# A change to a kernel

A Trainium2 kernel in raw Bass. Each change is traced through the code before it is run; then its result is given, and at the end why.

## The inputs

From the reference program:

~~~python
kernel_name = 'mk_perceiver_d1_seqx_r2_53ed5f'
~~~

The reference program's inputs, by name, type and shape:

~~~text
x: float32 [8, 64, 512]
ctx_1024: float32 [8, 1601, 512]
L0_xattn_Wq: float32 [512, 512]
L0_xattn_bq: float32 [512]
L0_xattn_Wk: float32 [512, 512]
L0_xattn_bk: float32 [512]
L0_xattn_Wv: float32 [512, 512]
L0_xattn_bv: float32 [512]
L0_xattn_Wo: float32 [512, 512]
L0_xattn_bo: float32 [512]
L0_attn_Wl: float32 [512, 512]
L0_attn_Wr: float32 [512, 512]
L0_attn_att_l: float32 [1, 64]
L0_attn_att_r: float32 [1, 64]
L0_attn_Wf: float32 [512, 512]
L0_attn_ln_gamma: float32 [512]
L0_attn_ln_beta: float32 [512]
L0_ffn_router_w: float32 [8, 512]
L0_ffn_router_b: float32 [8]
L0_ffn_w1: float32 [8, 4096, 512]
L0_ffn_b1: float32 [8, 4096]
L0_ffn_w2: float32 [8, 512, 2048]
L0_ffn_b2: float32 [8, 512]
~~~

## The kernel

This version passes the check below. Parts that the changes do not touch are left out, as marked.

~~~python
import concourse.bass as bass
from concourse import mybir
from contextlib import ExitStack
F32 = mybir.dt.float32
I32 = mybir.dt.int32
U32 = mybir.dt.uint32
ALU = mybir.AluOpType
ACT = mybir.ActivationFunctionType
AX = mybir.AxisListType
P = 128
B, S, D = 8, 64, 512
KEYS = 1601
TOK = B * S
T = TOK // P
KD = D // P
JF = KEYS // P
REST = KEYS - JF * P
J = JF + 1
H, HD = 8, 64
E, FF = 8, 2048
M2 = FF // P
W = 64
CH_MAX = 2 * TOK // W + E
PAIRS = B // 2
NC = (KEYS + 511) // 512
NCOLS = [min(512, KEYS - n * 512) for n in range(NC)]
PIECES = 4
SCALE = 1.0 / float(D / 16) ** 0.5
EPS = 1e-5
LOWEST = -3.0e38
class Order:
    def __init__(self, eng, sem, base=0):
        self.eng, self.sem, self.base, self.n = eng, sem, base, 0
    def step(self, ins):
        self.n += 1
        ins.then_inc(self.sem, 1)
        return self.n
    def settle(self, n=None):
        self.eng.wait_ge(self.sem, self.base + (self.n if n is None else n))
    def link(self, ins):
        self.step(ins)
        self.settle()
def perceiver_layer(nc, x, ctx_in, ctxT_in_, wq, bq, wk, bk, wv, bv, wo, bo, wl, wr, att_l, att_r, wf, gamma, beta,
                    rw, rb, w1, b1, w2, b2, out):
    es = ExitStack()
    def sem(name):
        return es.enter_context(nc.semaphore(name))
    with es:
        NW1 = M2 * 2 * KD * P
        NW2 = M2 * D
        NARENA = 53170
        arena = es.enter_context(nc.sbuf_tensor("arena", [P, NARENA], F32))
        psum = es.enter_context(nc.psum_tensor("psum", [P, 8 * 512], F32))
        bank = [psum[:, i * 512:(i + 1) * 512] for i in range(8)]
        base_i = es.enter_context(nc.sbuf_tensor("base_i", [P, 2, E + 1], I32))
        dest_i = es.enter_context(nc.sbuf_tensor("dest_i", [P, 2, T], I32))
        rows_in = nc.dram_tensor("rows_in", [(CH_MAX + 2) * W, D], F32, kind="Internal").ap()
        rows_out = nc.dram_tensor("rows_out", [(CH_MAX + 2) * W, D], F32, kind="Internal").ap()
        def area(start, *shape):
            n = 1
            for s in shape:
                n *= s
            assert start + n <= NARENA, start + n
            v = arena[:, start:start + n]
            if len(shape) == 1:
                return v
            names = "abcd"[:len(shape)]
            return v.rearrange(f"p ({' '.join(names)}) -> p {' '.join(names)}",
                               **dict(zip(names[1:], shape[1:])))
        W1A, W2A, W1B = 0, NW1, NW1 + NW2
        w1buf = [area(W1A, PIECES, 2, KD, 512), area(W1B, PIECES, 2, KD, 512)]
        w2buf = area(W2A, M2, D)
        NT = 2 * KD * KEYS
        NCTX = J * D
# ... lines 75 to 77 left out
        def take(*shape):
            nonlocal at
            n = 1
            for d_ in shape:
                n *= d_
            at += n
            return area(at - n, *shape)
        wv_s, wo_s, wl_s, wr_s, wf_s = (take(KD, D) for _ in range(5))
        wq_s, wk_s, xnT = wl_s, wr_s, wf_s
        wvo = wv_s
        pr = take(KEYS)
        ao = take(D)
        place = take(S)
        same = take(P)
        zeros = take(P)
        qkT = take(KD, TOK)
        x2T = qkT
        assert at <= W1B + NW1, at
        at = W1B + NW1
        xres = take(T, D)
        xn = take(T, D)
        ident = take(P)
        gate = take(2, T)
        shared = at
        gamma_s, beta_s = take(D), take(D)
        qp = take(KD, P)
        qT = area(at, KD, TOK)
        hsT, h_nat, hT, att_p = take(KD, P), take(D), take(KD, P), take(D)
        fr = take(H, HD + 1)
        wide = [take(D) for _ in range(2)]
        yn = att_p
        hs_nat = wide[0]
        bo_s = wide[0]
        bv_w = wide[1].rearrange("p (k c) -> p k c", k=KD)
        aT = hT
        ones = take(P)
        below = take(P)
        bq_s, bk_s, bv_s = take(KD), take(KD), take(KD)
        iota, iota2, over, tri = take(E), take(E), take(E), take(E + 1, E)
        rb_s, rw_s = take(E), take(KD, E)
        attl_s, attr_s = take(HD), take(HD)
        stats, mv, rstd, half = take(T, 6), take(T, 2), take(T), take(1)
        bkq = take(T)
        bkq1, mx, mxr, nb, den, rec = (take(1) for _ in range(6))
        hden = take(H)
        sl, sr, slm, srx = take(H), take(H), take(H), take(2)
        lg = take(T, E)
        over_prT = at
        prT = take(J, P)
        endB = at
        at = over_prT
        mxl = wide[0][:, 0:P]
        eq, cand, lg2, rank = (take(T, E) for _ in range(4))
        hot = take(2, T, E)
        cand2 = take(2, T, E)
        both = take(T + 1, E)
        top = take(2, T)
        idx, ew, wsum = take(T), take(T), take(T)
        dst_f = take(2, T)
        chs, basef = take(E), take(2, E + 1)
        cmp8, cmp9 = take(E, E), take(E + 1, E)
        endC = at
        at = shared
        b1_s = [take(PIECES, 512) for _ in range(2)]
        cols = take(D)
        b2_s = [cols[0:W, :], take(D)[0:W, :]]
        yrow = cols[W:P, :]
        xg, landed = take(D)[0:W, :], take(D)[0:W, :]
        xgT = take(KD, W)
        glu = [xn[:, 2, :], take(512)]
        hid = [xn[:, 3, :], take(512)]
        hidT = xn[:, 0:2, :].rearrange("p u (c n) -> p u c n", c=4)
        endD = at
        assert max(endB, endC, endD) <= NARENA, (endB, endC, endD)
        got = area(W1A, 2, T, D)
        x_in = [sem(f"x_in{t}") for t in range(T)]
        wq_in, wk_in = sem("wq_in"), sem("wk_in")
        small_in = sem("small_in")
        wide_in, gb_in = sem("bo_in"), sem("gamma_beta_in")
        ctxT_in = [sem(f"ctxT_in{n}") for n in range(NC)]
        ctx_in_s = sem("ctx_in")
        wc_in = sem("wc_in")
        ident_ok, const_ok = sem("ident_ok"), sem("const_ok")
        p_order, v_order, a_order = sem("p_order"), sem("v_order"), sem("a_order")
        var_ok = [sem(f"var{n}_ok") for n in range(4)]
        rstd_ok = [sem(f"rstd{n}_ok") for n in range(4)]
        xn_ok, xb_ok = sem("xn_ok"), sem("xb_ok")
        xt_done, xnT_ok = sem("xt_done"), sem("xnT_ok")
        q_done, qT_ok = sem("q_done"), sem("qT_ok")
        qk_done, qkT_ok = sem("qk_done"), sem("qkT_ok")
        bkq_done, bkq_ok = sem("bkq_done"), sem("bkq_ok")
        qp_ok, sc_done, row_order, nb_ok, exp_ok = sem("qp_ok"), sem("sc_done"), sem("row_order"), sem("nb_ok"), sem("exp_ok")
        prt_done, prT_ok = sem("prt_done"), sem("prT_ok")
        av_done, rec_ok, ao_ok, at_done, aT_ok = sem("av_done"), sem("rec_ok"), sem("ao_ok"), sem("at_done"), sem("aT_ok")
        wvo_in, bv_ok, bvo_done, bo_ok = sem("wvo_in"), sem("bv_ok"), sem("bvo_done"), sem("bo_ok")
        wvo_done, wvo_ok, x1b_ok = sem("wvo_done"), sem("wvo_ok"), sem("x1b_ok")
        o_done, x1_ok = sem("o_done"), sem("x1_ok")
        h_ok, ht_done, hT_ok = sem("h_ok"), sem("ht_done"), sem("hT_ok")
        fl_done, fr_done, fr_ok = sem("fl_done"), sem("fr_done"), sem("fr_ok")
        side_order, sr_ok, srT_done, mxl_ok, srm_done = sem("side_order"), sem("sr_ok"), sem("srT_done"), sem("mxl_ok"), sem("srm_done")
        spread_ok, st_done, arg_ok, pexp_ok = sem("spread_ok"), sem("st_done"), sem("arg_ok"), sem("pexp_ok")
        hs_done, hn_ok, hst_done, hsT_ok = sem("hs_done"), sem("hn_ok"), sem("hst_done"), sem("hsT_ok")
# ... lines 180 to 198 left out
        def hold(eng, sem_, value):
            eng.wait_ge(sem_, value)
            eng.sem_inc(passed[eng.engine], 1)
        def chunk_range(eng, e):
            lo = eng.value_load(base_i[0:1, 0, bass.ds(e, 1)], min_val=0, max_val=CH_MAX - 1)
            hi = eng.value_load(base_i[0:1, 0, bass.ds(e + 1, 1)], min_val=1, max_val=CH_MAX)
            return lo, hi
        def load_down(eng, e):
            for n in range(2):
                eng.dma_start(w2buf[:, n * (M2 // 2):(n + 1) * (M2 // 2), :].rearrange("p m d -> p (m d)"),
                             w2[bass.ds(e, 1), :, n * (NW2 // 2):(n + 1) * (NW2 // 2)].rearrange("o p c -> (o p) c"))\
                  .then_inc(w2_in[n], 16)
        def load_biases(eng, e, r):
            for a_ in range(2):
                eng.dma_start(b1_s[r][a_ * W:(a_ + 1) * W, :, :].rearrange("p q c -> p (q c)"),
                             b1[bass.ds(e, 1), a_, :].rearrange("o c -> (o c)").partition_broadcast(W)).then_inc(bias_in[r], 16)
            eng.dma_start(b2_s[r], b2[bass.ds(e, 1), :].rearrange("o c -> (o c)").partition_broadcast(W)).then_inc(bias_in[r], 16)
        @block.sync
        def _(sp):
            for t in range(T):
                sp.dma_start(xres[:, t, :], x[t * P:(t + 1) * P, :]).then_inc(x_in[t], 16)
            sp.dma_start(wq_s, wq).then_inc(wq_in, 16)
            sp.dma_start(wk_s, wk).then_inc(wk_in, 16)
            def load_turned(i, n):
                o_ = n * 2 * KD * 512
                w_ = 2 * KD * NCOLS[n]
                sp.dma_start(ctxT[n].rearrange("p a k c -> p (a k c)"),
                             ctxT_in_[bass.ds(i, 1), :, o_:o_ + w_].rearrange("o p c -> (o p) c")).then_inc(ctxT_in[n], 16)
            def load_rows(i):
                for a_ in range(2):
                    rows = ctx_in[bass.ds(i * 2 + a_, 1), :, :].rearrange("o k d -> (o k) d")
                    sp.dma_start(ctx[a_][:, 0:JF, :],
                                 rows[0:JF * P, :].rearrange("(p j) d -> p j d", j=JF)).then_inc(ctx_in_s, 16)
                    sp.dma_start(ctx[a_][0:REST, JF, :], rows[JF * P:KEYS, :]).then_inc(ctx_in_s, 16)
            for n in range(NC):
                load_turned(0, n)
            sp.dma_start(wv_s, wv).then_inc(wvo_in, 16)
            sp.dma_start(wo_s, wo).then_inc(wvo_in, 16)
            load_rows(0)
            sp.wait_ge(bkq_done, 1)
            for src, dst in ((wl, wl_s), (wr, wr_s), (wf, wf_s)):
                sp.dma_start(dst, src).then_inc(wc_in, 16)
            with sp.Fori(1, PAIRS) as i:
                for n in range(NC):
                    sp.wait_ge(sc_done, i * NC + (n + 1 - NC))
                    load_turned(i, n)
                sp.wait_ge(av_done, i)
                load_rows(i)
            def load_weights(e, r, pieces, last=None):
                for n in pieces:
                    if last is not None:
                        sp.wait_ge(up_done, last * PIECES + (n + 1))
                    sp.dma_start(w1buf[r][:, n, :, :, :].rearrange("p a k c -> p (a k c)"),
                                 w1[bass.ds(e, 1), :, n * (NW1 // PIECES):(n + 1) * (NW1 // PIECES)].rearrange("o p c -> (o p) c"))\
                      .then_inc(w1_in[r][n], 16)
            sp.wait_ge(const_ok, 1)
            wide_zeros = zeros.unsqueeze(1).to_broadcast([P, (CH_MAX + 2) * W * D // (P * P), P])
            for table in (rows_in, rows_out):
                sp.dma_start(table.rearrange("(p m) (k c) -> p (m k) c", p=P, c=P), wide_zeros).then_inc(filled, 16)
            sp.wait_ge(av_done, PAIRS)
            load_weights(0, 0, range(PIECES))
            load_down(sp, 0)
            sp.wait_ge(o_done, T)
            load_weights(1, 1, [0])
            sp.wait_ge(fr_done, T)
            load_weights(1, 1, [1])
            sp.wait_ge(wf_done, T)
            load_weights(1, 1, [2])
            sp.wait_ge(lg_done, T)
            sp.wait_ge(filled, 32)
            sp.wait_ge(xg_in, 16)
            load_weights(1, 1, [3])
            sp.wait_ge(base_ok, 1)
            with sp.Fori(0, E // 2 - 1) as ep:
                for r in range(2):
                    lo, _ = chunk_range(sp, ep * 2 + r)
                    last = sp.value_load(base_i[0:1, 1, bass.ds(ep * 2 + (r + 1), 1)], min_val=0, max_val=CH_MAX - 1)
                    sp.wait_ge(yrow_ok, lo + 1)
                    load_weights(ep * 2 + (r + 2), r, range(PIECES), last)
            for t in range(T):
                sp.wait_ge(res_ok, 2 * (t + 1))
                sp.dma_start(out[t * P:(t + 1) * P, :], xres[:, t, :]).then_inc(stored, 16)
            sp.wait_ge(stored, 16 * T)
        @block.gpsimd
        def _(pool):
            g = nc.gpsimd
            o = Order(pool, p_order)
            def layer_rstd(kind, n, col):
                pool.wait_ge(var_ok[kind], n + 1)
                g.tensor_tensor(rstd[:, col:col + 1], mv[:, col, 1:2], half, ALU.pow).then_inc(rstd_ok[kind], 1)
            o.link(g.memset(half, -0.5))
            o.link(g.memset(ident, 0.0))
            g.affine_select(out=ident, in_=ident, compare_op=ALU.not_equal, fill=1.0, base=0,
                            pattern=[[-1, P]], channel_multiplier=1).then_inc(ident_ok, 1)
            for n in range(T):
                layer_rstd(0, n, n)
            o.link(g.memset(ones, 1.0))
            o.link(g.memset(fr[:, :, HD:HD + 1], 1.0))
            o.link(g.memset(same, 0.0))
            o.link(g.memset(below, 1.0))
            o.link(g.memset(place, 0.0))
            o.link(g.memset(tri.rearrange("p a b -> p (a b)"), 0.0))
            for e in range(E):
                o.link(g.memset(iota[:, e:e + 1], float(e)))
                o.link(g.memset(iota2[:, e:e + 1], float(e + 2 * E)))
                o.link(g.memset(over[:, e:e + 1], float(W * e) if e else -1.0))
            o.settle()
            o.link(g.affine_select(out=below, in_=below, compare_op=ALU.is_ge, fill=0.0, base=-1,
                                   pattern=[[1, P]], channel_multiplier=-1))
            o.link(g.affine_select(out=place, in_=place, compare_op=ALU.not_equal, fill=1.0, base=0,
                                   pattern=[[-1, S]], channel_multiplier=1))
            o.link(g.affine_select(out=place, in_=place, compare_op=ALU.not_equal, fill=1.0, base=-S,
                                   pattern=[[-1, S]], channel_multiplier=1))
# ... lines 312 to 316 left out
            pool.wait_ge(small_in, 16 * 7)
            g.tensor_copy(bv_w, bv_s.unsqueeze(2).to_broadcast([P, KD, P])).then_inc(bv_ok, 1)
            def queries(i):
                g.tensor_copy(qp, qkT[:, :, bass.ds(i * P, P)]).then_inc(qp_ok, 1)
            def tile_rows(ap, t):
                return ap[:, bass.ds(t, 1), :].rearrange("p o d -> p (o d)")
            def tile_c(t, more):
                layer_rstd(1, t, 1)
                if more:
                    pool.wait_ge(sc_done, t * NC + 2 * NC)
                    queries(t + 2)
                pool.wait_ge(h_ok, t + 1)
                rows = tile_rows(xres, t)
                g.tensor_tensor(rows, rows, beta_s, ALU.add).then_inc(x1b_ok, 1)
                layer_rstd(2, t, 2)
                layer_rstd(3, t, 3)
# ... lines 333 to 338 left out
            for t in range(T):
                g.tensor_tensor(xres[:, t, :], xres[:, t, :], bo_s, ALU.add).then_inc(xb_ok, 1)
            pool.wait_ge(gb_in, 32)
            with pool.Fori(0, PAIRS - 2) as t:
# ... lines 343 to 348 left out
            for k in range(2):
                for t in range(T):
                    pool.indirect_dma_start(
                        out=rows_in, out_offset=bass.IndirectOffsetOnAxis(ap=dest_i[:, k, t:t + 1].bitcast(U32), axis=0),
                        in_=xn[:, t, :], in_offset=None).then_inc(scattered, 16)
            pool.wait_ge(gate_ok, 1)
            pool.wait_ge(scattered, 16 * 2 * T)
# ... lines 356 to 371 left out
            for t in range(T):
                for k in range(2):
                    pool.indirect_dma_start(
                        out=got[:, k, t, :], out_offset=None, in_=rows_out,
                        in_offset=bass.IndirectOffsetOnAxis(ap=dest_i[:, k, t:t + 1].bitcast(U32), axis=0)).then_inc(got_in[t], 16)
        @block.scalar
        def _(act):
# ... lines 379 to 383 left out
            act.dma_start(rb_s, rb.partition_broadcast(P)).then_inc(small_in, 16)
            act.dma_start(attl_s, att_l.partition_broadcast(P)).then_inc(small_in, 16)
            act.dma_start(attr_s, att_r.partition_broadcast(P)).then_inc(small_in, 16)
            act.dma_start(gamma_s, gamma.partition_broadcast(P)).then_inc(gb_in, 16)
            act.dma_start(beta_s, beta.partition_broadcast(P)).then_inc(gb_in, 16)
# ... lines 389 to 402 left out
            def wide_exp(i):
                act.wait_ge(nb_ok, i + 1)
                a.activation(pr, psum[:, 0:KEYS], ACT.Exp, bias=nb, scale=SCALE, accum_out=den).then_inc(exp_ok, 1)
            def turned_exps(i):
                for n in range(NC):
                    act.wait_ge(prt_done, i * NC + (n + 1))
                    if n < NC - 1:
                        ins = a.activation(prT[:, 4 * n:4 * n + 4, :], bank[n].rearrange("p (j c) -> p j c", j=4), ACT.Copy)
                    else:
                        ins = a.activation(prT[0:REST, JF, :], bank[n][0:REST, 0:P], ACT.Copy)
                    ins.then_inc(prT_ok, 1)
            def turned(dst, src, done, n, ok):
                act.wait_ge(done, n)
                a.activation(dst, src.rearrange("p (k c) -> p k c", k=KD), ACT.Copy).then_inc(ok, 1)
            def turned_x2(t):
                turned(x2T[:, :, t * P:(t + 1) * P], bank[t], x2t_done, t + 1, xT_ok)
            def right_side(t):
                act.wait_ge(fr_done, t + 1)
                a.activation(fr[:, :, 0:HD], bank[7].rearrange("p (h d) -> p h d", h=H), ACT.Copy).then_inc(fr_ok, 1)
            def heads(t):
                act.wait_ge(arg_ok, t + 1)
                a.activation(att_p, att_p, ACT.Exp).then_inc(pexp_ok, 1)
                turned(hsT, bank[5], hst_done, t + 1, hsT_ok)
# ... lines 426 to 431 left out
            with act.Fori(1, PAIRS) as i:
                turned(hT, bank[5], ht_done, i, hT_ok)
                wide_exp(i)
                right_side(i - 1)
# ... lines 436 to 438 left out
            for t in range(T - 1):
                turned_x2(t)
            turned(hT, bank[5], ht_done, T, hT_ok)
            right_side(PAIRS - 1)
            heads(PAIRS - 1)
# ... lines 444 to 454 left out
            def expert(e):
                lo, hi = chunk_range(act, e)
                with act.Fori(lo, hi) as c:
                    for u in range(2):
                        act.wait_ge(lin_ok, c * 2 + (u + 1))
                        a.activation(glu[u], glu[u], ACT.Silu).then_inc(silu_ok, 1)
                        act.wait_ge(hidt_done, c * 2 + (u + 1))
                        a.activation(hidT[:, u, :, :], bank[5 + u][:, :].rearrange("p (c n) -> p c n", c=4),
                                     ACT.Copy).then_inc(hidT_ok, 1)
                return hi
            def next_down(e, hi):
                act.wait_ge(down_done, hi)
                load_down(act, e + 1)
# ... lines 468 to 477 left out
        def _(pe):
            mm = nc.tensor.matmul
            def tr(dst, src, n=P):
                return nc.tensor.transpose(dst, src, ident[0:n, 0:n])
            def blocks(dst, lhs, rhs):
                for k in range(KD):
                    ins = mm(dst, lhs(k), rhs(k), start=(k == 0), stop=(k == KD - 1))
                return ins
            pe.wait_ge(ident_ok, 1)
            for t in range(T):
# ... lines 488 to 493 left out
            for m in range(KD):
                blocks(bank[(0, 1, 6, 7)[m]][:, :], lambda k: wq_s[:, k, m * P:(m + 1) * P], lambda k: xnT[:, k, :])\
                    .then_inc(q_done, 1)
            pe.wait_ge(qT_ok, KD)
            pe.wait_ge(wk_in, 16)
            for m in range(KD):
                blocks(bank[2 + m][:, :], lambda k: wk_s[:, k, m * P:(m + 1) * P], lambda k: qT[:, k, :])\
                    .then_inc(qk_done, 1)
            for t in range(T):
                ins = blocks(bank[0][:, t:t + 1], lambda k: qT[:, k, t * P:(t + 1) * P], lambda k: bk_s[:, k:k + 1])
            ins.then_inc(bkq_done, 1)
            pe.wait_ge(qkT_ok, KD)
            pe.wait_ge(bkq_ok, 1)
            def scores(i, n):
                hold(pe, ctxT_in[n], i * 16 + 16)
                for k in range(KD):
                    for a_ in range(2):
                        ins = mm(psum[a_ * S:(a_ + 1) * S, n * 512:n * 512 + NCOLS[n]], qp[:, k, a_ * S:(a_ + 1) * S],
                                 ctxT[n][:, a_, k, :], start=(k == 0), stop=(k == KD - 1))
                ins.then_inc(sc_done, 1)
            def turn_exps(i):
                hold(pe, exp_ok, i + 1)
                for n in range(NC):
                    for j in range(4 * n, min(4 * n + 4, J)):
                        w_ = REST if j == JF else P
                        ins = tr(bank[n][0:w_, (j % 4) * P:(j % 4 + 1) * P], pr[:, j * P:j * P + w_])
                    ins.then_inc(prt_done, 1)
            def weigh(i, js):
                for j in js:
                    if j == 0:
                        hold(pe, ctx_in_s, i * 64 + 64)
                    if j % 4 == 0:
                        hold(pe, prT_ok, i * NC + (j // 4 + 1))
                    w_ = REST if j == JF else P
                    for a_ in range(2):
                        ins = mm(bank[4][a_ * S:(a_ + 1) * S, :], prT[0:w_, j, a_ * S:(a_ + 1) * S], ctx[a_][0:w_, j, :],
                                 start=(j == 0), stop=(j == J - 1))
                    if j == J - 1:
                        ins.then_inc(av_done, 1)
            def turn(dst, src, ok, n, done):
                hold(pe, ok, n)
                for k in range(KD):
                    ins = tr(dst[:, k * P:(k + 1) * P], src[:, k * P:(k + 1) * P])
                ins.then_inc(done, 1)
            def project(dst, lhsT, w_, ok, n, done):
                hold(pe, ok, n)
                blocks(dst, lambda k: lhsT[:, k, :], lambda k: w_[:, k, :]).then_inc(done, 1)
            def fold_projections():
                pe.wait_ge(wvo_in, 32)
                pe.wait_ge(bv_ok, 1)
                blocks(bank[7], lambda k: bv_w[:, k, :], lambda k: wo_s[:, k, :]).then_inc(bvo_done, 1)
                for m in range(KD):
                    if m == KD - 1:
                        pe.wait_ge(bo_ok, 1)
                    blocks(bank[4 + m], lambda k: wv_s[:, k, m * P:(m + 1) * P], lambda k: wo_s[:, k, :]).then_inc(wvo_done, 1)
            def turn_x2(t):
                turn(bank[t], xn[:, t, :], xn2_ok, t + 1, x2t_done)
            def logits(t):
                pe.wait_ge(xT_ok, t + 1)
                blocks(bank[4][:, t * E:(t + 1) * E], lambda k: x2T[:, k, t * P:(t + 1) * P], lambda k: rw_s[:, k, :])\
                    .then_inc(lg_done, 1)
            def step_bc(i, b, c):
                t = i - 1
                if b:
                    hold(pe, qp_ok, i + 1)
                    scores(i, 0)
                else:
                    turn_x2(0)
                if c:
                    project(bank[7], aT, wvo, aT_ok, t + 1, o_done)
                if b:
                    scores(i, 1)
                    scores(i, 2)
                else:
                    turn_x2(1)
                    turn_x2(2)
                    logits(0)
                if c:
                    hold(pe, y_free, t + 1)
                    turn(bank[5], h_nat, h_ok, t + 1, ht_done)
                if b:
                    scores(i, 3)
                else:
                    logits(1)
                    logits(2)
                if c:
                    project(bank[6], hT, wl_s, hT_ok, t + 1, fl_done)
                    blocks(bank[7], lambda k: hT[:, k, :], lambda k: wr_s[:, k, :]).then_inc(fr_done, 1)
                else:
                    fold_projections()
                if b:
                    turn_exps(i)
                if not c:
                    pe.wait_ge(wvo_ok, KD)
                if c:
                    hold(pe, sr_ok, t + 1)
                    tr(bank[5][0:H, 0:P], sr).then_inc(srT_done, 1)
                if b:
                    weigh(i, range(0, 2))
                if c:
                    hold(pe, mxl_ok, t + 1)
                    mm(bank[5][:, 256:256 + H], mxl[0:H, :], ident[0:H, 0:H], start=True, stop=True).then_inc(srm_done, 1)
                if b:
                    weigh(i, range(2, 5))
                if c:
                    hold(pe, spread_ok, t + 1)
                    for n in range(2):
                        ins = mm(bank[6 + n], same, wide[n], start=True, stop=True)
                    ins.then_inc(st_done, 1)
                if b:
                    weigh(i, range(5, 8))
                if c:
                    hold(pe, pexp_ok, t + 1)
                    for h in range(H):
                        for b_ in range(2):
                            n = h % 4 * (HD + 1)
                            ins = mm(bank[6 + h // 4][b_ * S:(b_ + 1) * S, n:n + HD + 1], att_p[b_ * S:(b_ + 1) * S, h * S:(h + 1) * S],
                                     fr[b_ * S:(b_ + 1) * S, h, :], start=True, stop=True)
                    ins.then_inc(hs_done, 1)
                if b:
                    weigh(i, range(8, 10))
                if c:
                    turn(bank[5], hs_nat, hn_ok, t + 1, hst_done)
                if b:
                    weigh(i, range(10, J))
                if c:
                    project(bank[5], hsT, wf_s, hsT_ok, t + 1, wf_done)
                if b:
                    turn(bank[7], ao, ao_ok, i + 1, at_done)
            step_bc(0, True, False)
            pe.wait_ge(const_ok, 1)
            pe.wait_ge(wc_in, 16 * 3)
            with pe.Fori(1, PAIRS) as i:
                step_bc(i, True, True)
            step_bc(PAIRS, False, True)
            turn_x2(T - 1)
# ... lines 630 to 636 left out
            def turn_rows(arrived, n):
                hold(pe, arrived, n)
                for k in range(KD):
                    ins = tr(bank[7][:, k * W:(k + 1) * W], xg[:, k * P:(k + 1) * P], W)
                ins.then_inc(xgt_done, 1)
            def up(r, q):
                for k in range(KD):
                    for a_ in range(2):
                        ins = mm(bank[q][a_ * W:(a_ + 1) * W, :], xgT[:, k, :], w1buf[r][:, q, a_, k, :],
                                 start=(k == 0), stop=(k == KD - 1))
                ins.then_inc(up_done, 1)
            def turn_hidden(c, u):
                pe.wait_ge(hid_ok, c * 2 + (u + 1))
                for n in range(4):
                    ins = tr(bank[5 + u][:, n * P:(n + 1) * P], hid[u][:, n * P:(n + 1) * P])
                ins.then_inc(hidt_done, 1)
            def down(u, n):
                for a_ in range(2):
                    ins = mm(bank[4][a_ * W:(a_ + 1) * W, :], hidT[:, u, n, a_ * W:(a_ + 1) * W],
                             w2buf[:, (u * 4 + n) * 2 + a_, :], start=(u == 0 and n == 0), stop=(u == 1 and n == 3))
                if u == 1 and n == 3:
                    ins.then_inc(down_done, 1)
# ... lines 659 to 674 left out
                                turn_hidden(c, 1)
                        turn_rows(xg_ok, c + 1)
                        hold(pe, w2_in[1], ep * 32 + (16 * r + 16))
                        hold(pe, hidT_ok, c * 2 + 2)
                        for n in range(4):
                            down(1, n)
        @block.vector
        def _(dve):
            v = nc.vector
            o = Order(dve, v_order)
            def norm_stats(kind, col, src, oc):
                dve.sem_inc(passed[dve.engine], 1)
                oc.link(v.bn_stats(stats[:, col, :], src))
                dve.sem_inc(passed[dve.engine], 1)
                oc.link(v.bn_aggr(mv[:, col, :], stats[:, col, :]))
                v.tensor_scalar(mv[:, col, 1:2], mv[:, col, 1:2], EPS, None, ALU.add).then_inc(var_ok[kind], 1)
            def normalise(kind, n, col, dst, src):
                dve.wait_ge(rstd_ok[kind], n + 1)
                return v.tensor_scalar(dst, src, mv[:, col, 0:1], rstd[:, col:col + 1], ALU.subtract, ALU.mult)
            for t in range(T):
                dve.wait_ge(x_in[t], 16)
                norm_stats(0, t, xres[:, t, :], o)
                if t:
                    normalise(0, t - 1, t - 1, xn[:, t - 1, :], xres[:, t - 1, :]).then_inc(xn_ok, 1)
            normalise(0, T - 1, T - 1, xn[:, T - 1, :], xres[:, T - 1, :]).then_inc(xn_ok, 1)
            def tile_rows(ap, t):
                return ap[:, bass.ds(t, 1), :].rearrange("p o d -> p (o d)")
            def row_max(i):
                ob = Order(dve, row_order, i * 3)
                ob.link(v.tensor_copy(bkq1, bkq[:, bass.ds(i, 1)]))
                hold(dve, sc_done, i * NC + NC)
                ob.link(v.tensor_reduce(mx, psum[:, 0:KEYS], AX.X, ALU.max))
                ob.link(v.tensor_tensor(mxr, mx, bkq1, ALU.add))
                v.tensor_scalar(nb, bkq1, mxr, SCALE, ALU.subtract, ALU.mult).then_inc(nb_ok, 1)
            def row_recip(i):
                dve.wait_ge(exp_ok, i + 1)
                v.reciprocal(rec, den).then_inc(rec_ok, 1)
            def attended(i):
                hold(dve, av_done, i + 1)
                hold(dve, rec_ok, i + 1)
                v.tensor_scalar(ao, bank[4], rec, None, ALU.mult).then_inc(ao_ok, 1)
            def add_cross(t):
                on = Order(dve, n_order, t * 13)
                hold(dve, o_done, t + 1)
                rows = tile_rows(xres, t)
                on.link(v.tensor_tensor(rows, bank[7], rows, ALU.add))
                norm_stats(1, 1, rows, on)
                normalise(1, t, 1, h_nat, rows).then_inc(h_ok, 1)
            def side(t, n):
                os_ = Order(dve, side_order, t * 10 + 4 * n)
                tmp = wide[n]
                if n:
                    dve.wait_ge(fr_ok, t + 1)
                    os_.link(v.scalar_tensor_tensor(out=tmp.rearrange("p (h d) -> p h d", h=H), in0=fr[:, :, 0:HD], scalar=0.01,
                                                    in1=fr[:, :, 0:HD], op0=ALU.mult, op1=ALU.max))
                else:
                    dve.wait_ge(fl_done, t + 1)
                    os_.link(v.tensor_scalar(tmp, bank[6], 0.01, None, ALU.mult))
                    os_.link(v.tensor_tensor(tmp, bank[6], tmp, ALU.max))
                th = tmp.rearrange("p (h d) -> p h d", h=H)
                att = (attl_s, attr_s)[n]
                os_.link(v.tensor_tensor(th, th, att.unsqueeze(1).to_broadcast([P, H, HD]), ALU.mult))
                ins = v.tensor_reduce((sl, sr)[n], th, AX.X, ALU.add)
                if n:
                    ins.then_inc(sr_ok, 1)
                else:
                    os_.link(ins)
            def spread_left(t):
                os_ = Order(dve, side_order, t * 10 + 6)
                dve.wait_ge(srT_done, t + 1)
                os_.link(v.tensor_reduce(srx[0:H, :], bank[5][0:H, 0:P].rearrange("h (b m) -> h b m", b=2), AX.X, ALU.max))
                v.tensor_copy(mxl[0:H, :].rearrange("h (b m) -> h b m", b=2),
                              srx[0:H, :].unsqueeze(2).to_broadcast([H, 2, S])).then_inc(mxl_ok, 1)
                dve.wait_ge(srm_done, t + 1)
                os_.link(v.tensor_tensor(slm, sl, bank[5][:, 256:256 + H], ALU.add))
                mask = place.unsqueeze(1).to_broadcast([P, H, S])
                os_.link(v.tensor_tensor(wide[0].rearrange("p (h n) -> p h n", h=H), sl.unsqueeze(2).to_broadcast([P, H, S]), mask, ALU.mult))
                v.tensor_tensor(wide[1].rearrange("p (h n) -> p h n", h=H), slm.unsqueeze(2).to_broadcast([P, H, S]), mask, ALU.mult)\
                    .then_inc(spread_ok, 1)
            def exponents(t):
                os_ = Order(dve, side_order, t * 10 + 9)
                dve.wait_ge(st_done, t + 1)
                os_.link(v.tensor_tensor(att_p.rearrange("p (h n) -> p h n", h=H), bank[6].rearrange("p (h n) -> p h n", h=H),
                                         sr.unsqueeze(2).to_broadcast([P, H, S]), ALU.add))
                v.tensor_tensor(att_p, att_p, bank[7], ALU.subtract).then_inc(arg_ok, 1)
            def shares(t):
                on = Order(dve, n_order, t * 13 + 3)
                dve.wait_ge(hs_done, t + 1)
                sums = [bank[6 + n][:, 0:4 * (HD + 1)].rearrange("p (h d) -> p h d", h=4) for n in range(2)]
                for n in range(2):
                    on.link(v.reciprocal(hden[:, 4 * n:4 * n + 4].unsqueeze(2), sums[n][:, :, HD:HD + 1]))
                to = hs_nat.rearrange("p (h d) -> p h d", h=H)
                for n in range(2):
                    ins = v.tensor_tensor(to[:, 4 * n:4 * n + 4, :], sums[n][:, :, 0:HD],
                                          hden[:, 4 * n:4 * n + 4].unsqueeze(2).to_broadcast([P, 4, HD]), ALU.mult)
                    if n:
                        ins.then_inc(hn_ok, 1)
                    else:
                        on.link(ins)
            def add_self(t):
                on = Order(dve, n_order, t * 13 + 6)
                dve.wait_ge(wf_done, t + 1)
                on.link(v.tensor_tensor(yn, bank[5], h_nat, ALU.add))
                dve.sem_inc(y_free, 1)
                norm_stats(2, 2, yn, on)
                on.link(v.scalar_tensor_tensor(out=yn, in0=yn, scalar=mv[:, 2, 0:1], in1=gamma_s, op0=ALU.subtract, op1=ALU.mult))
                rows = tile_rows(xres, t)
                hold(dve, x1b_ok, t + 1)
                hold(dve, rstd_ok[2], t + 1)
                on.link(v.scalar_tensor_tensor(out=rows, in0=yn, scalar=rstd[:, 2:3], in1=rows, op0=ALU.mult, op1=ALU.add))
                norm_stats(3, 3, rows, on)
                normalise(3, t, 3, tile_rows(xn, t), rows).then_inc(xn2_ok, 1)
            dve.wait_ge(bkq_ok, 1)
            dve.wait_ge(small_in, 16 * 7)
            dve.sem_inc(y_free, 1)
            dve.wait_ge(wide_in, 16)
            dve.wait_ge(bvo_done, 1)
            v.tensor_tensor(bo_s, bank[7], bo_s, ALU.add).then_inc(bo_ok, 1)
            row_max(0)
            row_recip(0)
            attended(0)
            dve.wait_ge(xb_ok, T)
            dve.wait_ge(gb_in, 32)
            with dve.Fori(1, PAIRS) as i:
                t = i - 1
                add_cross(t)
                row_max(i)
                side(t, 0)
                row_recip(i)
                side(t, 1)
                spread_left(t)
                exponents(t)
                shares(t)
                attended(i)
                add_self(t)
            t = PAIRS - 1
            add_cross(t)
            side(t, 0)
            side(t, 1)
            spread_left(t)
            exponents(t)
            shares(t)
            add_self(t)
            v.memset(both[:, T, :], 0.0)
            dve.wait_ge(lg_done, T)
            wideE = lambda ap: ap.unsqueeze(2).to_broadcast([P, T, E])
            wideT = lambda ap: ap.unsqueeze(1).to_broadcast([P, T, E])
            o.link(v.tensor_tensor(lg, bank[4][:, 0:T * E].rearrange("p (t e) -> p t e", t=T), wideT(rb_s), ALU.add))
            def pick(src, best, hot_):
                o.link(v.tensor_reduce(best, src, AX.X, ALU.max))
                o.link(v.tensor_tensor(eq, src, wideE(best), ALU.is_equal))
                o.link(v.scalar_tensor_tensor(out=cand, in0=eq, scalar=-2.0 * E, in1=wideT(iota2), op0=ALU.mult, op1=ALU.add))
                o.link(v.tensor_reduce(idx, cand, AX.X, ALU.min))
                o.link(v.tensor_tensor(hot_, wideT(iota), wideE(idx), ALU.is_equal))
            pick(lg, top[:, 0, :], hot[:, 0, :, :])
            o.link(v.scalar_tensor_tensor(out=lg2, in0=hot[:, 0, :, :], scalar=LOWEST, in1=lg, op0=ALU.mult, op1=ALU.add))
            pick(lg2, top[:, 1, :], hot[:, 1, :, :])
            v.tensor_tensor(both[:, 0:T, :], hot[:, 0, :, :], hot[:, 1, :, :], ALU.add).then_inc(hot_ok, 1)
            v.tensor_tensor(ew, top[:, 1, :], top[:, 0, :], ALU.subtract).then_inc(top_ok, 1)
            dve.wait_ge(rank_done, 1)
            o.link(v.tensor_tensor(cmp8, bank[5][:, T * E:(T + 1) * E].unsqueeze(2).to_broadcast([P, E, E]),
                                   over.unsqueeze(1).to_broadcast([P, E, E]), ALU.is_gt))
            o.link(v.tensor_reduce(chs, cmp8, AX.X, ALU.add))
            o.link(v.tensor_tensor(cmp9, chs.unsqueeze(1).to_broadcast([P, E + 1, E]), tri, ALU.mult))
            o.link(v.tensor_reduce(basef[:, 0, :], cmp9, AX.X, ALU.add))
            o.link(v.scalar_tensor_tensor(out=rank, in0=wideT(basef[:, 0, 0:E]), scalar=float(W),
                                          in1=bank[5][:, 0:T * E].rearrange("p (t e) -> p t e", t=T), op0=ALU.mult, op1=ALU.add))
            o.link(v.tensor_tensor(cand2, hot, rank.unsqueeze(1).to_broadcast([P, 2, T, E]), ALU.mult))
            o.link(v.tensor_reduce(dst_f, cand2, AX.X, ALU.add))
            v.tensor_copy(dest_i[:, :, :], dst_f).then_inc(dest_ok, 1)
            o.link(v.tensor_scalar(basef[:, 1, :], basef[:, 0, :], -1.0, None, ALU.add))
            v.tensor_copy(base_i[:, :, :], basef).then_inc(base_ok, 1)
            dve.wait_ge(ew_ok, 1)
            o.link(v.tensor_scalar(wsum, ew, 1.0, None, ALU.add))
            o.link(v.reciprocal(gate[:, 0, :], wsum))
            v.tensor_tensor(gate[:, 1, :], gate[:, 0, :], ew, ALU.mult).then_inc(gate_ok, 1)
            dve.wait_ge(xgt_done, 1)
            dve.wait_ge(dest_ok, 1)
            dve.wait_ge(gate_ok, 1)
            turned_rows = bank[7][:, 0:KD * W].rearrange("p (k c) -> p k c", k=KD)
            v.tensor_copy(xgT, turned_rows).then_inc(xgT_ok, 1)
            with dve.Fori(0, E // 2) as ep:
                for r in range(2):
                    lo, hi = chunk_range(dve, ep * 2 + r)
                    hold(dve, bias_in[r], ep * 48 + 48)
                    with dve.Fori(lo, hi) as c:
                        oc = Order(dve, sum_order, c * 3)
                        for u in range(2):
                            hold(dve, up_done, c * PIECES + (2 * u + 1))
                            v.tensor_tensor(glu[u], bank[2 * u][:, :], b1_s[r][:, 2 * u, :], ALU.add).then_inc(lin_ok, 1)
                            hold(dve, up_done, c * PIECES + (2 * u + 2))
                            oc.link(v.tensor_tensor(hid[u], bank[2 * u + 1][:, :], b1_s[r][:, 2 * u + 1, :], ALU.add))
                            dve.wait_ge(silu_ok, c * 2 + (u + 1))
                            v.tensor_tensor(hid[u], hid[u], glu[u], ALU.mult).then_inc(hid_ok, 1)
                        dve.wait_ge(xgt_done, c + 2)
                        v.tensor_copy(xgT, turned_rows).then_inc(xgT_ok, 1)
                        dve.wait_ge(y_stored, c * 16 + 16)
                        hold(dve, down_done, c + 1)
                        oc.link(v.tensor_tensor(yrow, bank[4][0:W, :], b2_s[r], ALU.add))
                        v.tensor_tensor(yrow, bank[4][W:P, :], yrow, ALU.add).then_inc(yrow_ok, 1)
            for t in range(T):
                dve.wait_ge(got_in[t], 32)
                for k in range(2):
                    v.scalar_tensor_tensor(out=xres[:, t, :], in0=got[:, k, t, :], scalar=gate[:, k, t:t + 1],
                                           in1=xres[:, t, :], op0=ALU.mult, op1=ALU.add).then_inc(res_ok, 1)
                    if k == 0:
                        dve.wait_ge(res_ok, 2 * t + 1)
def kernel(**inputs):
# ... lines 883 to 886 left out
    def cols(vec):
        return vec.reshape(-1, P).T
    def rows_of(mat):
        return mat.reshape(-1, P, mat.shape[1]).transpose(1, 0, 2)
    w1 = a["L0_ffn_w1"].reshape(E, 2, 2, 2, 512, KD, P)
    b1 = a["L0_ffn_b1"].reshape(E, 2, 2, 2, 512)
# ... lines 893 to 898 left out
    arrays = {
# ... lines 900 to 906 left out
        "wl": rows_of(a["L0_attn_Wl"].T), "wr": rows_of(a["L0_attn_Wr"].T),
        "att_l": a["L0_attn_att_l"].reshape(HD), "att_r": a["L0_attn_att_r"].reshape(HD),
        "wf": rows_of(a["L0_attn_Wf"].T), "gamma": a["L0_attn_ln_gamma"], "beta": a["L0_attn_ln_beta"],
        "rw": rows_of(a["L0_ffn_router_w"].T), "rb": a["L0_ffn_router_b"],
# ... lines 911 to 916 left out
    ins, args = {}, []
    for name, arr in arrays.items():
        arr = np.ascontiguousarray(arr)
        ins[f"in_{name}"] = arr
        args.append(nc.dram_tensor(f"in_{name}", arr.shape, mybir.dt.from_np(arr.dtype), kind="ExternalInput").ap())
    args.append(nc.dram_tensor("out", (TOK, D), F32, kind="ExternalOutput").ap())
    perceiver_layer(nc, *args)
    r = run_bass_kernel_spmd(nc, [ins], core_ids=[0])
    return r.results[0]["out"].reshape(B, S, D)
~~~

## The check

Each version is built for the chip and then run in the instruction-level simulator with its race detector on. The run must end, and the outputs must be finite and agree with the reference within bounds. A version can fail by a data race, a semaphore race, a deadlock, NaN or inf, wrong values, a read of memory that it has not written, or a refusal by the build. The simulator fills memory that was never written with NaN and refuses most reads of bytes that still belong to an earlier tile.

## Change 1, to the kernel above

~~~diff
--- before.py
+++ after.py
@@ -126,7 +126,7 @@
         prT = take(J, P)
         endB = at
         at = over_prT
-        mxl = wide[0][:, 0:P]
+        mxl = wide[1][:, 0:P]
         eq, cand, lg2, rank = (take(T, E) for _ in range(4))
         hot = take(2, T, E)
         cand2 = take(2, T, E)
@@ -577,8 +577,8 @@
                     logits(1)
                     logits(2)
                 if c:
-                    project(bank[6], hT, wl_s, hT_ok, t + 1, fl_done)
-                    blocks(bank[7], lambda k: hT[:, k, :], lambda k: wr_s[:, k, :]).then_inc(fr_done, 1)
+                    project(bank[7], hT, wr_s, hT_ok, t + 1, fr_done)
+                    blocks(bank[6], lambda k: hT[:, k, :], lambda k: wl_s[:, k, :]).then_inc(fl_done, 1)
                 else:
                     fold_projections()
                 if b:
@@ -720,31 +720,29 @@
                 on.link(v.tensor_tensor(rows, bank[7], rows, ALU.add))
                 norm_stats(1, 1, rows, on)
                 normalise(1, t, 1, h_nat, rows).then_inc(h_ok, 1)
-            def side(t, n):
-                os_ = Order(dve, side_order, t * 10 + 4 * n)
-                tmp = wide[n]
-                if n:
-                    dve.wait_ge(fr_ok, t + 1)
-                    os_.link(v.scalar_tensor_tensor(out=tmp.rearrange("p (h d) -> p h d", h=H), in0=fr[:, :, 0:HD], scalar=0.01,
-                                                    in1=fr[:, :, 0:HD], op0=ALU.mult, op1=ALU.max))
-                else:
-                    dve.wait_ge(fl_done, t + 1)
-                    os_.link(v.tensor_scalar(tmp, bank[6], 0.01, None, ALU.mult))
-                    os_.link(v.tensor_tensor(tmp, bank[6], tmp, ALU.max))
-                th = tmp.rearrange("p (h d) -> p h d", h=H)
-                att = (attl_s, attr_s)[n]
-                os_.link(v.tensor_tensor(th, th, att.unsqueeze(1).to_broadcast([P, H, HD]), ALU.mult))
-                ins = v.tensor_reduce((sl, sr)[n], th, AX.X, ALU.add)
-                if n:
-                    ins.then_inc(sr_ok, 1)
-                else:
-                    os_.link(ins)
-            def spread_left(t):
-                os_ = Order(dve, side_order, t * 10 + 6)
+            def by_head(ap):
+                return ap.rearrange("p (h d) -> p h d", h=H)
+            def right(t):
+                os_ = Order(dve, side_order, t * 10)
+                th = by_head(wide[1])
+                dve.wait_ge(fr_ok, t + 1)
+                os_.link(v.scalar_tensor_tensor(out=th, in0=fr[:, :, 0:HD], scalar=0.01, in1=fr[:, :, 0:HD], op0=ALU.mult, op1=ALU.max))
+                os_.link(v.tensor_tensor(th, th, attr_s.unsqueeze(1).to_broadcast([P, H, HD]), ALU.mult))
+                v.tensor_reduce(sr, th, AX.X, ALU.add).then_inc(sr_ok, 1)
+            def left(t):
+                os_ = Order(dve, side_order, t * 10 + 2)
+                tmp, th = wide[0], by_head(wide[0])
+                dve.wait_ge(fl_done, t + 1)
+                os_.link(v.tensor_scalar(tmp, bank[6], 0.01, None, ALU.mult))
+                os_.link(v.tensor_tensor(tmp, bank[6], tmp, ALU.max))
                 dve.wait_ge(srT_done, t + 1)
                 os_.link(v.tensor_reduce(srx[0:H, :], bank[5][0:H, 0:P].rearrange("h (b m) -> h b m", b=2), AX.X, ALU.max))
                 v.tensor_copy(mxl[0:H, :].rearrange("h (b m) -> h b m", b=2),
                               srx[0:H, :].unsqueeze(2).to_broadcast([H, 2, S])).then_inc(mxl_ok, 1)
+                os_.link(v.tensor_tensor(th, th, attl_s.unsqueeze(1).to_broadcast([P, H, HD]), ALU.mult))
+                os_.link(v.tensor_reduce(sl, th, AX.X, ALU.add))
+            def spread_left(t):
+                os_ = Order(dve, side_order, t * 10 + 7)
                 dve.wait_ge(srm_done, t + 1)
                 os_.link(v.tensor_tensor(slm, sl, bank[5][:, 256:256 + H], ALU.add))
                 mask = place.unsqueeze(1).to_broadcast([P, H, S])
@@ -799,9 +797,9 @@
                 t = i - 1
                 add_cross(t)
                 row_max(i)
-                side(t, 0)
                 row_recip(i)
-                side(t, 1)
+                right(t)
+                left(t)
                 spread_left(t)
                 exponents(t)
                 shares(t)
@@ -809,8 +807,8 @@
                 add_self(t)
             t = PAIRS - 1
             add_cross(t)
-            side(t, 0)
-            side(t, 1)
+            right(t)
+            left(t)
             spread_left(t)
             exponents(t)
             shares(t)
~~~

### Trace

1. The hunks, in order.
- `mxl` moves from `wide[0][:, 0:P]` to `wide[1][:, 0:P]` (arena alias, same shape).
- `step_bc`, PE: the `wr_s` product into bank 7 with `fr_done` now precedes the `wl_s` product into bank 6 with `fl_done`. The hold on `hT_ok` goes with the first.
- DVE: `side(t, 0)` and `side(t, 1)` become `right(t)` and `left(t)`. The bank 5 maximum and the `mxl` copy move from `spread_left` into `left`. Bases of `side_order` change to 0, 2 and 7.
- Loop: `row_recip(i)` now precedes both sides, with `right` before `left`.
- Tail after the loop: `right(t)`, `left(t)`.

2. Do the `side_order` bases fit? `right` links twice (leaky maximum, multiply): t*10+2. `left` starts at 2 and links tensor_scalar, maximum, bank 5 reduce, multiply and reduce: five, giving 7. `spread_left` starts at 7 with two links (`slm`, `wide[0]`): 9. `exponents` starts at 9 and adds one: 10. For t=0 the waits run 1..10, for t=1 11..20, for t=3 31..40. Each base equals the count already reached, so no value is unreachable or early.

3. Is `wide[1]` free when `mxl` is written? `right` reads it in `v.tensor_reduce(sr, th, ...)`, which increments `sr_ok`. PE holds `sr_ok` before the transpose that raises `srT_done`, and `left` waits for `srT_done` before the copy into `mxl[0:H, :]`. That closes the WAR. The reader is `mm(bank[5][:, 256:256 + H], mxl[0:H, :], ...)`, held by `mxl_ok`; `spread_left` waits `srm_done` before it overwrites `wide[1]`. Rows 0:8 and columns 0:128 are all written by the copy before the read.

4. Is `wide[0]` intact across the inserted copy? `th` is `wide[0]`; the copy writes `wide[1]`. The multiply follows the linked maximum, and the `sl` reduce is linked before `spread_left` reads `sl` or overwrites `wide[0]`. The Trainium skill warns that same-engine read-after-write on the Vector engine is not safe without a semaphore; here every dependent pair has a link. `srx` is linked before the copy. `sr` reaches `exponents` through `sr_ok`, `srT_done` and the later waits.

5. First trip, older uses of the two wide areas. `bv_w` in `wide[1]` was read by PE before `bvo_done`, which DVE waits for. `bo_s` in `wide[0]` was read by Pool up to `xb_ok`, waited to T before the loop. On later trips the PE reads of `wide[n]` end at `st_done`, and those of `hs_nat` come before `hst_done`, `hsT_ok` and `wf_done`, which `add_self` waits for. Both are closed.

6. Banks. Bank 7 held the output product, read by `add_cross` before `h_ok`; the chain `h_ok`, `ht_done`, `hT_ok` precedes the new first product. Bank 6 was last read in `shares` of the previous trip, long before the present `h_ok`. ACT now reads bank 7 while PE writes bank 6: different banks. The next write to banks 6 and 7 holds `spread_ok`; DVE has by then linked its bank 6 reads and passed `fr_ok`. Bank 5: DVE's maximum is linked before `mxl_ok`, and PE's column write at 256 holds `mxl_ok`. No bank conflict appears.

7. Can the new order of waits cycle? DVE after `row_max(i)` waits `exp_ok`, which ACT raises in `wide_exp(i)` after `nb_ok`; that is already given. ACT then does `right_side(i - 1)` on `fr_done`. PE issues both products, then needs `exp_ok` for `turn_exps`, which does not depend on `right` or `left`. PE then needs `sr_ok`, from `right`, which needs only `fr_ok`. `left` needs `fl_done`, already issued, then `srT_done`. Lines 436 to 438 on ACT are left out; the printed lines show no cycle. One hold stays on PE in this place and none is added on DVE, so the `passed` counts are unchanged.

8. Other users of `fr_done` and `fl_done`. The printed users of `fr_done` are ACT's `right_side` and SP:
`sp.wait_ge(fr_done, T)` then `load_weights(1, 1, [1])`.
Does that wait still protect everything under piece 1? Before the change `fr_done` was raised by the later of the two products, so it covered reads of both `wl_s` and `wr_s`. Now T=4 is reached when the last `wr_s` product ends, with the `wl_s` product still to run.

9. The addresses. NW1 = 16·2·4·128 = 16384, NW2 = 16·512 = 8192, W1B = 24576. A piece is 2·4·512 = 4096 words, so piece 1 of `w1buf[1]` is 28672..32768. The start of `take` lies in lines 75 to 77, left out, but it can be bounded. From `wv_s` through `qkT` the takes are 5·2048 + 1601 + 512 + 64 + 128 + 128 + 2048 = 14721. The assert `at <= W1B + NW1` = 40960 puts the start at most at 26239. The context buffers need NT + 2·NCTX = 12808 + 13312 = 26120, which fits if they are laid in sequence. With start 26120: `wv_s` 26120..28168, `wo_s` ..30216, `wl_s` 30216..32264, `wr_s` 32264..34312. Piece 1 covers all of `wl_s`. Even at 26239 `wl_s` is 30335..32383, inside it. The staging in SP agrees: piece 0 after `o_done`, piece 1 after `fr_done`, piece 2 after `wf_done`.

10. Does anything else order this load after the last `wl_s` read? SP's earlier waits are `const_ok`, `av_done` at 4 and `o_done` at 4; all precede the `wl_s` product of t=3. `load_weights` is called with `last=None`, so it adds no `up_done` wait. SP never waits on `fl_done` here, and the `wf_done` wait comes only after the load is issued. The final `step_bc(PAIRS, False, True)` therefore issues `blocks(bank[6], ..., wl_s[:, k, :])` with the DMA into the same words released by the preceding matmul. The Trainium skill says matmuls complete in program order, but that does not make an earlier matmul's increment cover later ones. The read and the DMA write are unordered.

11. Weighing. The counters, the `mxl` move, the banks and the wait order all close. The lost cover of `fr_done` over `wl_s` is in the dependency structure on every schedule, at t=3. Data may happen to arrive late enough to leave values right, yet the race detector has two unordered accesses to SBUF. The forecast is a data race between SP's load of weight piece 1 for expert 1 and PE's last read of `wl_s`.

Verdict before the run: it fails with a data race (chance of passing: 4 in 100).

### Result

The version failed with a data race.

~~~text
RaceCondition: Single-core race (core 0)
WRITE(arena) without proper synchronization with prior op READ(arena) which is PE instruction #553, but this WRITE is only synchronized with PE instructions through #552. The current op is SDMA packets on HWDGE queue of SP (qSPDynamicHW) engines 0,1,2,3,4,5,6,7,8,9,10,11,12,13,14,15 (#52 on engine 0).
Prior Instruction I-1426 :  PE Matmult out=[dt.float32@psum_set+3072:[[4096, 128], [1, 512]]] in=[dt.float32@arena_set+30216:[[53170, 128], [1, 512]], dt.float32@arena_set+47752:[[53170, 128], [1, 128]]] start_tensor_calc=True stop_tensor_calc=False tile_size=(128, 128) tile_position=(0, 0) 
Current Instruction I-149 :  SP DMACopy wait:S[fr_done]>=4 out=[dt.float32@arena_set+28672:[[53170, 128], [1, 4096]]] in=[dt.float32@in_w1_set+2101248:[[16384, 128], [1, 4096]]] queue=qSPDynamicHW mode=Copy oob_is_err=True cce_op=AluOpType.bypass single_packet=False ant_dge_precooked=True  update:S[w1_in1_1]+=16
~~~

## Trying a fix

Step 8 found this, and steps 9 and 10 complete it. The SP DMACopy waits only for `fr_done` >= 4 and writes from 28672 for 4096 words. PE #553 reads `wl_s` at 30216 for bank 6, while the wait covers PE only through #552.

~~~diff
--- before.py
+++ after.py
@@ -261,5 +261,5 @@
             sp.wait_ge(o_done, T)
             load_weights(1, 1, [0])
-            sp.wait_ge(fr_done, T)
+            sp.wait_ge(fl_done, T)
             load_weights(1, 1, [1])
             sp.wait_ge(wf_done, T)
~~~

`fl_done` is raised by the last `wl_s` matmul, and matmuls complete in program order, so T covers the final reads of both `wl_s` and `wr_s` under piece 1. The printed code raises it once per tile, so T is reached exactly and no later increment can race with SP's wait. PE does not need this load to get there, so no cycle arises. The remaining risk is a hidden second fault in the reordered vector work or a left-out line. Chance of passing: 93 in 100.

The patched version passed the check.

The run confirms the one-line patch under the simulator's schedule; it was not run on a chip. It cures the fault, since `fl_done` is now raised after both products' reads. It adds no more order than needed and keeps every part of the change: the load of piece 1 again follows the later product, as it did before. The printed waits on `fr_done` and `fl_done` show no second place to mend.

## Why change 1 failed

The deciding rule, from the message and the code, is that a semaphore orders only what precedes its increment. Before the change the `wl_s` product came first, so `fr_done` covered both products. The Trainium skill's TensorE page says that matmuls complete in program order. A chip is exposed too: the skill's architecture overview calls unsynced concurrent access a real hazard. Whether the DMA's latency would hide it there is not run.

The trace in hindsight. The forecast was right, and steps 8 to 10 decided it. The start of the takes in step 9 rested on left-out lines and an assumed sequence; the message's 30216 confirms it. Step 10's list, "SP's earlier waits are `const_ok`, `av_done` at 4 and `o_done` at 4", is incomplete: SP also waits on `bkq_done` and `sc_done`, and neither covers the read. The patched version, with only this wait changed, agrees with the trace that the `mxl` move and the `side_order` bases close, though no run tested those hunks alone. Step 7 left ACT's omitted lines open; the pass shows no deadlock there.

To carry over. When two instructions on one engine swap order, find every wait on either one's semaphore, on other queues too, and check whether it relied on the later increment to cover the accesses of both.
